# A change to a kernel

A Trainium2 kernel in raw Bass. Each change is traced through the code before it is run; then its result is given, and at the end why.

## The kernel

This version passes the check below. Parts that the changes do not touch are left out, as marked.

~~~python
from contextlib import ExitStack
import numpy as np
import concourse.bass as bass
from concourse import mybir
ALU = mybir.AluOpType
ACT = mybir.ActivationFunctionType
AX = mybir.AxisListType
F32 = mybir.dt.float32
F32R = mybir.dt.float32r
I32 = mybir.dt.int32
P = 128
def build_block(nc, x, Wq, bq, Wk, bk, Wv, bv, Wo, bo, m, router_w, gate_up, down, shared_gate, shared_up,
                shared_down, out):
    B, S, D = x.shape
    HEADS = m.shape[0]
    HD = D // HEADS
    E, _, F2 = gate_up.shape
    F = F2 // 2
    SF = shared_gate.shape[0]
    T = B * S
    NT = T // P
    TB = S // P
    Q = 4
    NQ = NT // Q
    QB = TB // Q
    KC = SF // P
    NG = -(-(NT + E - 1) // Q)
    SLOT_TILES = NG * Q
    SLOTS = SLOT_TILES * P
    QKV = 3 * D
    W = D + 1
    QRING = 2
    RING = 3
    EPS = 1e-5
    EC = 4
    C1 = 5
    ZERO_LOADS = 8
    ZW = SLOT_TILES * W // ZERO_LOADS
    POOL_FINAL = NQ - 4
    POOL_QUADS = 5
    EARLY = NQ - 2
    assert D == P and F == P and QB == 2 and NG == 12 and KC == 4
    x_slots = nc.dram_tensor("x_slots", (SLOTS, W), F32, kind="Internal").ap()
    y_rows = nc.dram_tensor("y_rows", (1 + T + SLOTS, D), F32, kind="Internal").ap()
    x_rows = x.rearrange("b (j p) d -> p (b j) d", p=P)
    out_rows = out.rearrange("b (j p) d -> p (b j) d", p=P)
    with ExitStack() as ctx:
        def sb(name, shape, dt=F32):
            return ctx.enter_context(nc.sbuf_tensor(name, shape, dt))
        def sem(name):
            return ctx.enter_context(nc.semaphore(name))
        xres = sb("xres", [P, NT, D])
        h_rows = sb("h_rows", [P, NT, W])
# ... lines 54 to 62 left out
        ident = sb("ident", [P, P])
        before = sb("before", [P, P])
# ... lines 65 to 67 left out
        rwT = sb("rwT", [P, 2, E], F32R)
        sgT = sb("sgT", [P, 2, SF], F32R)
        suT = sb("suT", [P, 2, SF], F32R)
        sdT = sb("sdT", [P, KC * D])
        w_gu = sb("w_gu", [P, 2, E, F2], F32R)
        w_dn = sb("w_dn", [P, E, D])
# ... lines 74 to 91 left out
        PARTS = (slice(0, Q * EARLY), slice(Q * EARLY, NT))
# ... lines 93 to 99 left out
        with ExitStack() as attention:
            def sb_a(name, shape, dt=F32):
                return attention.enter_context(nc.sbuf_tensor(name, shape, dt))
            w_raw = sb_a("w_raw", [P, 2, EC, F2])
            qkv = sb_a("qkv", [P, QRING, Q, QKV])
            sq = sb_a("sq", [P, Q, 2 * D])
            xT = sb_a("xT", [P, 2, Q * P])
            hT_raw = sb_a("hT_raw", [P, 2, Q * P])
            qT = sb_a("qT", [P, RING, Q * P])
            ss = sb_a("ss", [P, 2, Q, 2 * HEADS])
# ... lines 110 to 117 left out
            m_col = sb_a("m_col", [P, 1])
            m_tmp = sb_a("m_tmp", [P, 4])
            head_mask = sb_a("head_mask", [P, D])
            rw_in = sb_a("rw_in", [E, D])
            sg_in = sb_a("sg_in", [P, KC, D])
            su_in = sb_a("su_in", [P, KC, D])
            sd_in = sb_a("sd_in", [P, SF])
        xgT = sb("xgT", [P, 2, 2, Q * P], F32R)
        e_actT = sb("e_actT", [P, 2, Q * P])
        xg = sb("xg", [P, 2, Q, W])
# ... lines 128 to 133 left out
        bank = [ctx.enter_context(nc.psum_tensor(f"bank{i}", [P, 512], F32)) for i in range(4)]
        pair = ctx.enter_context(nc.psum_tensor("quad_banks", [P, 4, 512], F32))
        ps_xT, ps_qy, ps_vk, ps_log = bank
        ps_y = bank[0:2]
        ps_gT, ps_aT, ps_yg = bank[3], bank[1], bank[2]
        setup_bank = bank[3]
        ld_x = [sem(f"ld_x{c}") for c in range(NQ)]
        ld_we = [sem(f"ld_we{n}") for n in range(E // EC)]
        ld_wd, ld_m = sem("ld_wd"), sem("ld_m")
        ld_b, ld_wo, ld_wa, ld_ws = sem("ld_b"), sem("ld_wo"), sem("ld_wa"), sem("ld_ws")
        we_hi, we_lo = sem("we_hi"), sem("we_lo")
        k_col, k_id, k_pool, k_ids = sem("k_col"), sem("k_id"), sem("k_pool"), sem("k_ids")
        z_done, zero_st = sem("z_done"), sem("zero_st")
        dch = sem("dch")
        ach = sem("ach")
        m_step = sem("m_step")
        var1, std1, rstd1 = sem("var1"), sem("std1"), sem("rstd1")
        center_rdy, wc_mm, wc_rdy, bo_add = sem("center_rdy"), sem("wc_mm"), sem("wc_rdy"), sem("bo_add")
        xT_mm, xT_sb = sem("xT_mm"), sem("xT_sb")
        qkv_mm, qkv_sb, sq_done, ss_done = sem("qkv_mm"), sem("qkv_sb"), sem("sq_done"), sem("ss_done")
        ssum, nrm, rn_rdy = sem("ssum"), sem("nrm"), sem("rn_rdy")
        v_rdy, q_rdy = sem("v_rdy"), sem("q_rdy")
        vk_mm, vkm_rdy, wb_mm, wb_rdy = sem("vk_mm"), sem("vkm_rdy"), sem("wb_mm"), sem("wb_rdy")
        qT_mm, qT_sb, y_mm, x1_rdy = sem("qT_mm"), sem("qT_sb"), sem("y_mm"), sem("x1_rdy")
        var2, std2, rstd2, h_rdy = sem("var2"), sem("std2"), sem("rstd2"), sem("h_rdy")
        su_mm, su_cp, su_lo, log_mm = sem("su_mm"), sem("su_cp"), sem("su_lo"), sem("log_mm")
        hT_hi_rdy, hT_rdy = sem("hT_hi_rdy"), sem("hT_rdy")
        top_rdy, score_rdy, hs_rdy, cnt_rdy, cnt_mm, pos_rdy, eid_rdy = (
            sem("top_rdy"), sem("score_rdy"), sem("hs_rdy"), sem("cnt_rdy"), sem("cnt_mm"), sem("pos_rdy"),
# ... lines 163 to 175 left out
        fin, out_st = sem("fin"), sem("out_st")
        block = ctx.enter_context(nc.Block())
        def tiles(c):
            return range(Q * c, Q * c + Q)
        STEPS = NQ + 3
        SPLIT_STEPS = (2, 4, 6, 8)
        def live(c):
            return 0 <= c < NQ
        def attended(s):
            return [c for c in range(NQ) if min(c + 3, NQ + 1) == s]
        def turned(s):
            return [c for c in range(NQ) if min(c + 4, NQ + 2) == s]
        turns = [("x", 0), ("x", 1)]
        for s in range(1, STEPS):
            turns += [("h", c) for c in turned(s)] + [("x", s + 1)] * live(s + 1)
        turn_no = {turn: n + 1 for n, turn in enumerate(turns)}
        def slots(dram, g):
            return dram[bass.ds(g * (Q * P), Q * P), :].rearrange("(j p) d -> p j d", p=P)
        def gate_up_banks(par):
            return pair[:, 2 * par:2 * par + 2, :].rearrange("p a (b n) -> p (a b) n", b=2)
        def over_groups(step, eng, filler=lambda k: None):
            step(0, 1, (1, 0))
            step(1, 0, (2, 1, 0))
            step(1, 1, (3, 2, 1, 0))
            step(2, 0)
            step(2, 1)
            for i in range(3, NG // 2):
                step(i, 0)
                step(i, 1)
            step(NG // 2, 0, (3, 2, 1))
            filler(0)
            step(NG // 2, 1, (3, 2))
            filler(1)
            step(NG // 2 + 1, 0, (3,))
        @block.sync
        def _(sp):
            for c in range(NQ):
                sp.dma_start(xres[:, Q * c:Q * c + Q, :], x_rows[:, Q * c:Q * c + Q, :]).then_inc(ld_x[c], 16)
                if c == 0:
                    for n, b in enumerate((bq, bk, bv)):
                        sp.dma_start(b_qkv[:, D * n:D * n + D], b.partition_broadcast(P)).then_inc(ld_b, 16)
                if c == 1:
                    sp.dma_start(b_o[:], bo.partition_broadcast(P)).then_inc(ld_wo, 16)
                    sp.dma_start(w_o[:], Wo).then_inc(ld_wo, 16)
            sp.dma_start(sg_in[:], shared_gate.rearrange("(k f) h -> f k h", f=P)).then_inc(ld_ws, 16)
            sp.dma_start(su_in[:], shared_up.rearrange("(k f) h -> f k h", f=P)).then_inc(ld_ws, 16)
            sp.dma_start(sd_in[:], shared_down).then_inc(ld_ws, 16)
            sp.dma_start(rw_in[:], router_w).then_inc(ld_ws, 16)
            sp.wait_ge(z_done, 1)
            rows = x_slots.rearrange("(p r) d -> p (r d)", p=P)
            zeros = w_raw[:, 1].rearrange("p e n -> p (e n)")
            for i in range(ZERO_LOADS):
                sp.dma_start(rows[:, i * ZW:(i + 1) * ZW], zeros[:, 0:ZW]).then_inc(zero_st, 16)
            for n in range(E // EC):
                if n == 1:
                    sp.wait_ge(zero_st, 16 * ZERO_LOADS)
                if n >= 2:
                    sp.wait_ge(we_lo, n - 1)
                e = slice(n * EC, n * EC + EC)
                sp.dma_start(w_raw[:, n % 2], gate_up[e].rearrange("e h f -> h e f")).then_inc(ld_we[n], 16)
            sp.dma_start(w_dn[:], down.rearrange("e f h -> f e h")).then_inc(ld_wd, 16)
            def load_group(g, par):
                sp.dma_start(xg[:, par], slots(x_slots, g)).then_inc(xg_ld[par], 16)
            def experts(i, par, stages=(3, 2, 1, 0)):
                g = i * 2 + par
                if 0 in stages:
                    if not (isinstance(i, int) and g < 2):
                        sp.wait_ge(gT_mm, g - 1)
                        sp.wait_ge(home_rdy, g - 1)
                    load_group(g, par)
            for landed in scat:
                sp.wait_ge(landed, 16 * NT // 2)
            experts(0, 0, (0,))
            over_groups(experts, sp)
            for landed in back:
                sp.wait_ge(landed, 16 * SLOT_TILES // 2)
            y_home = y_rows[1:1 + T, :].rearrange("(j p) d -> p j d", p=P)
            for c in [c for two in zip(range(POOL_FINAL), range(POOL_FINAL, NQ)) for c in two]:
                sp.dma_start(h_rows[:, Q * c:Q * c + Q, 0:D], y_home[:, Q * c:Q * c + Q, :]).then_inc(ld_y[c], 16)
            for c in range(POOL_FINAL):
                sp.wait_ge(fin_pool, c + 1)
                sp.dma_start(out_rows[:, Q * c:Q * c + Q, :], xres[:, Q * c:Q * c + Q, :]).then_inc(out_st, 16)
            sp.wait_ge(out_st, 16 * NQ)
        @block.gpsimd
        def _(pool):
# ... lines 261 to 291 left out
            def scale_heads(c, col, r_col, done):
                pool.wait_ge(rn_rdy, c + 1)
                v = qkv[:, c % QRING, :, col:col + D].rearrange("p j (n d) -> p j n d", d=HD)
                r = rn[:, c % 2, :, r_col:r_col + HEADS].unsqueeze(3).broadcast_to([P, Q, HEADS, HD])
                g.tensor_tensor(v, v, r, ALU.mult).then_inc(done, 1)
            def add_bo(c):
                if c == 0:
                    pool.wait_ge(ld_wo, 16 * 2)
                pool.wait_ge(var1, c + 1)
                pool.wait_ge(xT_mm, turn_no["x", c])
                r = xres[:, Q * c:Q * c + Q, :]
                g.tensor_tensor(r, r, b_o[:].unsqueeze(1).broadcast_to([P, Q, D]), ALU.add).then_inc(bo_add, 1)
            def hT_lo(c):
                pool.wait_ge(hT_hi_rdy, c + 1)
                g.tensor_tensor(hT[:, 1, 512 * c:512 * c + 512], hT_raw[:, c % 2],
                                hT[:, 0, 512 * c:512 * c + 512].bitcast(F32), ALU.subtract).then_inc(hT_rdy, 1)
            def split_lo(n):
                e = slice(n * EC, n * EC + EC)
                pool.wait_ge(we_hi, n + 1)
                g.tensor_tensor(w_gu[:, 1, e, :], w_raw[:, n % 2], w_gu[:, 0, e, :].bitcast(F32), ALU.subtract
                                ).then_inc(we_lo, 1)
            def scale_h(c):
                t = slice(Q * c, Q * c + Q)
                pool.wait_ge(score_rdy, 1)
                pool.wait_ge(xT_mm, turn_no["h", c])
                g.tensor_tensor(h_rows[:, t, 0:D], h_rows[:, t, 0:D], score[:, t].unsqueeze(2).broadcast_to([P, Q, D]),
                                ALU.mult).then_inc(hs_pool, 1)
            for s in range(STEPS):
# ... lines 320 to 342 left out
            for g_no in range(NG):
                pool.wait_ge(home_rdy, g_no + 1)
                pool.wait_ge(yg_rdy, g_no + 1)
                for n in range(Q * g_no, Q * g_no + Q):
                    if n >= 2:
                        pool.wait_ge(back[n % 2], 16 * (n // 2))
                    g.indirect_dma_start(out=y_rows, out_offset=bass.IndirectOffsetOnAxis(ap=home[:, n:n + 1], axis=0),
                                         in_=yg[:, n, :], in_offset=None).then_inc(back[n % 2], 16)
            for c in range(POOL_FINAL):
                pool.wait_ge(ld_y[c], 16)
                pool.wait_ge(y_free, c + 2)
                r = xres[:, Q * c:Q * c + Q, :]
                g.tensor_tensor(r, r, h_rows[:, Q * c:Q * c + Q, 0:D], ALU.add).then_inc(fin_pool, 1)
        @block.scalar
        def _(act):
            a = nc.scalar
            act.dma_start(m_col[:], m.unsqueeze(1).broadcast_to([HEADS, HD])).then_inc(ld_m, 16)
            for dst, src in ((w_qkv[:, 0:D], Wq), (w_qkv[:, D:2 * D], Wk), (w_qkv[:, 2 * D:QKV], Wv)):
                act.dma_start(dst, src).then_inc(ld_wa, 16)
            act.wait_ge(xT_mm, turn_no["x", 0])
            a.copy(xT[:, 0], ps_xT[:]).then_inc(xT_sb, 1)
            act.wait_ge(ld_m, 16)
            act.wait_ge(k_col, 1)
            a.activation(m_tmp[:, 0:1], m_col[:], ACT.Exp, bias=zero_col[:], scale=-1.0).then_inc(ach, 1)
            act.wait_ge(m_step, 1)
            a.activation(m_tmp[:, 3:4], m_tmp[:, 2:3], ACT.Exp, bias=zero_col[:],
                         scale=-float(np.log(S))).then_inc(ach, 1)
            def std(dst, mv, var, done, c):
                t = slice(Q * c, Q * c + Q)
                act.wait_ge(var, c + 1)
                a.activation(dst[:, t], mv[:, t, 1], ACT.Sqrt, bias=eps_col[:], scale=1.0).then_inc(done, 1)
            def norm_h(c):
                act.wait_ge(rstd2, c + 1)
                for t in tiles(c):
                    last = a.activation(h_rows[:, t, 0:D], xres[:, t, :], ACT.Identity, bias=nm2[:, t:t + 1],
                                        scale=rs2[:, t:t + 1])
                last.then_inc(h_rdy, 1)
            def xT_copy(c):
                act.wait_ge(xT_mm, turn_no["x", c])
                if c >= 2:
                    act.wait_ge(qkv_mm, 2 * (c - 1))
                a.copy(xT[:, c % 2], ps_xT[:]).then_inc(xT_sb, 1)
            def hT_hi(c):
                act.wait_ge(xT_mm, turn_no["h", c])
                if c >= 2:
                    act.wait_ge(hT_rdy, c - 1)
                a.copy(hT_raw[:, c % 2], ps_xT[:]).then_inc(xT_sb, 1)
                act.wait_ge(xT_sb, turn_no["h", c])
                a.copy(hT[:, 0, 512 * c:512 * c + 512], hT_raw[:, c % 2]).then_inc(hT_hi_rdy, 1)
            def square(c):
                act.wait_ge(qkv_sb, 2 * (c + 1))
                if c >= 1:
                    act.wait_ge(ss_done, c)
                a.activation(sq[:], qkv[:, c % QRING, :, 0:2 * D], ACT.Square).then_inc(sq_done, 1)
            def head_norms(c):
                act.wait_ge(ssum, c + 1)
                if c >= 2:
                    act.wait_ge(q_rdy, c - 1)
                a.activation(rn[:, c % 2], ss[:, c % 2], ACT.Sqrt).then_inc(nrm, 1)
            def qT_copy(c):
                act.wait_ge(qT_mm, c + 1)
                if c >= RING:
                    act.wait_ge(y_mm, c - RING + 1)
                a.copy(qT[:, c % RING], ps_qy[:]).then_inc(qT_sb, 1)
            def wb_copy(b):
                act.wait_ge(wb_mm, b + 1)
                if b >= 2:
                    act.wait_ge(y_mm, QB * (b - 1))
                a.copy(wb[:, b % 2], ps_vk[:, D:2 * D]).then_inc(wb_rdy, 1)
            def split_hi(n):
                act.wait_ge(ld_we[n], 16)
                a.copy(w_gu[:, 0, n * EC:n * EC + EC, :], w_raw[:, n % 2]).then_inc(we_hi, 1)
            def weights_hi(n):
                act.wait_ge(su_mm, n + 1)
                dst = sdT[:] if n == 2 else (sgT, suT, None, rwT)[n][:, 0]
                a.copy(dst, setup_bank[:, 0:dst.shape[1]]).then_inc(su_cp, 1)
            def take_scores(i):
                act.wait_ge(top_rdy, i + 1)
                a.activation(score[:, PARTS[i]], top[:, PARTS[i]], ACT.Sigmoid).then_inc(score_rdy, 1)
            def silu_shared(c, k):
                n = c * KC + k
                act.wait_ge(s_gu_mm, n + 1)
                a.activation(sg_act[:, k % 2], pair[:, 2 * (k % 2)], ACT.Silu).then_inc(s_silu, 1)
            act.wait_ge(wc_mm, 1)
            a.copy(w_c[:], pair[:, 0, 0:QKV]).then_inc(wc_rdy, 1)
            std(rs1, mv1, var1, std1, 0)
            xT_copy(1)
            for s in range(STEPS):
                if live(s + 1):
                    std(rs1, mv1, var1, std1, s + 1)
                if s in SPLIT_STEPS:
                    split_hi(SPLIT_STEPS.index(s))
                for c in turned(s):
                    hT_hi(c)
                if 1 <= s < 5:
                    weights_hi(s - 1)
                if live(s):
                    square(s)
                if live(s - 1):
                    qT_copy(s - 1)
                if attended(s):
                    std(rs2, mv2, var2, std2, attended(s)[0])
                if s >= 1 and live(s + 1):
                    xT_copy(s + 1)
                if live(s):
                    head_norms(s)
                if attended(s):
# ... lines 450 to 458 left out
            take_scores(0)
            take_scores(1)
            act.wait_ge(score_rdy, 2)
            act.wait_ge(xT_mm, 2 * NQ)
            for t in range(Q * POOL_QUADS, NT):
                row = h_rows[:, t, 0:D]
                a.activation(row, row, ACT.Copy, scale=score[:, t:t + 1]).then_inc(hs_rdy, 1)
            silu_shared(0, 3)
            def shared(lo, hi):
                if lo > 0:
                    for k in range(2, KC):
                        silu_shared(lo, k)
                for c in range(lo + 1, hi):
                    for k in range(KC):
                        silu_shared(c, k)
                if hi < NQ:
                    experts(0, 0, (0,))
            def experts(i, par, stages=(3, 2, 1, 0)):
                g = i * 2 + par
                if 0 in stages:
                    act.wait_ge(gT_mm, g + 1)
                    a.copy(xgT[:, par, 0], ps_gT[:]).then_inc(gT_hi, 1)
                if 1 in stages:
                    act.wait_ge(e_gu_mm, g)
                    a.activation(eg_act[:, (par - 1) % 2], gate_up_banks((par - 1) % 2)[:, :, 0:F],
                                 ACT.Silu).then_inc(e_silu, 1)
                if 3 in stages:
                    act.wait_ge(e_dn_mm, g - 2)
                    a.copy(yg[:, bass.ds((g - 3) * Q, Q), :], ps_yg[:].rearrange("p (j d) -> p j d", d=D)
                           ).then_inc(yg_rdy, 1)
            shared(0, C1)
            over_groups(experts, act, lambda k: silu_shared(C1, k))
            shared(C1, NQ)
            for c in range(POOL_FINAL, NQ):
                act.wait_ge(fin, c - POOL_FINAL + 1)
                act.dma_start(out_rows[:, Q * c:Q * c + Q, :], xres[:, Q * c:Q * c + Q, :]).then_inc(out_st, 16)
        @block.vector
        def _(dve):
            v = nc.vector
# ... lines 498 to 502 left out
            def stats(c, st, mv, done):
                for t in tiles(c):
                    last = v.bn_stats(st[:, t, :], xres[:, t, :])
                link(last)
                for t in tiles(c):
                    last = v.bn_aggr(mv[:, t, :], st[:, t, :])
                last.then_inc(done, 1)
# ... lines 510 to 521 left out
                                       op1=ALU.mult).then_inc(rstd2, 1)
            def take_qkv(c):
                if c == 0:
                    dve.wait_ge(ld_b, 16 * 3)
                dve.wait_ge(rstd1, c + 1)
                if c >= QRING:
                    dve.wait_ge(qT_mm, c - QRING + 1)
                    dve.wait_ge(vk_mm, c - QRING + 1)
                for j, t in enumerate(tiles(c)):
                    if j % 2 == 0:
                        dve.wait_ge(qkv_mm, 2 * c + j // 2 + 1)
                    last = v.scalar_tensor_tensor(out=qkv[:, c % QRING, j, :], in0=pair[:, j, 0:QKV],
                                                  scalar=rs1[:, t:t + 1], in1=b_qkv[:], op0=ALU.mult, op1=ALU.add)
                    if j % 2:
                        last.then_inc(qkv_sb, 1)
            def head_sums(c):
                dve.wait_ge(sq_done, c + 1)
                if c >= 2:
                    dve.wait_ge(nrm, c - 1)
                v.tensor_reduce(ss[:, c % 2], sq[:].rearrange("p j (n d) -> p j n d", d=HD), AX.X, ALU.add
                                ).then_inc(ss_done, 1)
                dve.wait_ge(ss_done, c + 1)
                v.tensor_scalar(ss[:, c % 2], ss[:, c % 2], 1e-24, None, ALU.max).then_inc(ssum, 1)
# ... lines 545 to 547 left out
            def mask_vk(b):
                dve.wait_ge(vk_mm, QB * (b + 1))
                if b >= 2:
                    dve.wait_ge(wb_mm, b - 1)
                v.tensor_tensor(vkm[:, b % 2], ps_vk[:, 0:D], head_mask[:], ALU.mult).then_inc(vkm_rdy, 1)
            def add_attn(c):
                dve.wait_ge(y_mm, c + 1)
                dve.wait_ge(bo_add, c + 1)
                r = xres[:, Q * c:Q * c + Q, :]
                v.tensor_tensor(r, ps_qy[:].rearrange("p (j d) -> p j d", d=D), r, ALU.add).then_inc(x1_rdy, 1)
                dve.wait_ge(x1_rdy, c + 1)
                stats(c, st2, mv2, var2)
            def weights_lo(n):
                dve.wait_ge(su_cp, n + 1)
                w = (sgT, suT, None, rwT)[n]
                v.tensor_tensor(w[:, 1], setup_bank[:, 0:w.shape[2]], w[:, 0].bitcast(F32), ALU.subtract
                                ).then_inc(su_lo, 1)
            def act_shared(c, k):
                dve.wait_ge(s_silu, c * KC + k + 1)
                if not (isinstance(c, int) and c == 0 and k < 2):
                    dve.wait_ge(s_dn_mm, c * KC + k - 1)
                v.tensor_tensor(s_act[:, k % 2], pair[:, 2 * (k % 2) + 1], sg_act[:, k % 2], ALU.mult
                                ).then_inc(s_act_rdy, 1)
            dve.wait_ge(k_id, 1)
            v.tensor_scalar(center[:], ident[:], -1.0 / D, None, ALU.add).then_inc(center_rdy, 1)
            x_stats(0)
            dve.wait_ge(ach, 1)
# ... lines 575 to 578 left out
            for s in range(STEPS):
# ... lines 580 to 586 left out
                    add_attn(attended(s)[0])
                if live(s - 1) and (s - 1) % 2:
                    mask_vk((s - 1) // 2)
                if s in (1, 2, 4):
                    weights_lo(s - 1)
                if live(s):
                    head_sums(s)
# ... lines 594 to 668 left out
            def shared(lo, hi):
                if lo > 0:
                    for k in range(2, KC):
                        act_shared(lo, k)
                for c in range(lo + 1, hi):
                    act_shared(c, 0)
                    act_shared(c, 1)
                    act_shared(c, 2)
                    add_shared(c - 1)
                    act_shared(c, 3)
                if hi < NQ:
                    dve.wait_ge(k_ids, 2)
                    experts(0, 0, (0,))
                else:
                    for c in range(POOL_FINAL, NQ - 1):
                        add_experts(c)
                add_shared(hi - 1)
# ... lines 686 to 709 left out
        def _(pe):
            te = nc.tensor
            pe.wait_ge(k_id, 1)
            def center_weights():
                pe.wait_ge(center_rdy, 1)
                pe.wait_ge(ld_wa, 16 * 3)
                te.matmul(pair[:, 0, 0:QKV], center[:], w_qkv[:], start=True, stop=True).then_inc(wc_mm, 1)
            def turn(src, kind, c):
                n = turn_no[kind, c]
                if kind == "x":
                    pe.wait_ge(ld_x[c], 16)
                else:
                    pe.wait_ge(h_rdy, c + 1)
                if n > 1:
                    pe.wait_ge(xT_sb, n - 1)
                for j, t in enumerate(tiles(c)):
                    last = te.transpose(ps_xT[:, P * j:P * j + P], src[:, t, 0:D], ident[:])
                last.then_inc(xT_mm, 1)
            def project(c):
                if c == 0:
                    pe.wait_ge(wc_rdy, 1)
                pe.wait_ge(xT_sb, turn_no["x", c])
                for j in range(Q):
                    if j % 2 == 0 and c >= 1:
                        pe.wait_ge(qkv_sb, 2 * (c - 1) + j // 2 + 1)
                    last = te.matmul(pair[:, j, 0:QKV], xT[:, c % 2, P * j:P * j + P], w_c[:], start=True, stop=True)
                    if j % 2:
                        last.then_inc(qkv_mm, 1)
            def v_by_k(c):
                b, h = divmod(c, QB)
                if h == 0 and b >= 1:
                    pe.wait_ge(wb_rdy, b)
                pe.wait_ge(v_rdy, c + 1)
                for j in range(Q):
                    last = te.matmul(ps_vk[:, 0:D], qkv[:, c % QRING, j, 2 * D:QKV], qkv[:, c % QRING, j, D:2 * D],
                                     start=(h == 0 and j == 0), stop=(h == QB - 1 and j == Q - 1))
                last.then_inc(vk_mm, 1)
            def fold_wo(b):
                if b == 0:
                    pe.wait_ge(ld_wo, 16 * 2)
                pe.wait_ge(vkm_rdy, b + 1)
                te.matmul(ps_vk[:, D:2 * D], vkm[:, b % 2], w_o[:], start=True, stop=True).then_inc(wb_mm, 1)
            def turn_q(c):
                pe.wait_ge(q_rdy, c + 1)
                if c >= 2:
                    pe.wait_ge(x1_rdy, c - 1)
                if c >= 1:
                    pe.wait_ge(qT_sb, c)
                for j in range(Q):
                    last = te.transpose(ps_qy[:, P * j:P * j + P], qkv[:, c % QRING, j, 0:D], ident[:])
                last.then_inc(qT_mm, 1)
            def attend(c):
                pe.wait_ge(qT_sb, min(c + 2, NQ))
                pe.wait_ge(wb_rdy, c // QB + 1)
                if c >= 1:
                    pe.wait_ge(x1_rdy, c)
                for j in range(Q):
                    last = te.matmul(ps_qy[:, P * j:P * j + P], qT[:, c % RING, P * j:P * j + P], wb[:, c // QB % 2],
                                     start=True, stop=True)
                last.then_inc(y_mm, 1)
            def split_product(out, lhs, rhs):
                te.matmul(out, lhs[:, 0], rhs[:, 0], start=True, stop=False)
                te.matmul(out, lhs[:, 0], rhs[:, 1], start=False, stop=False)
                return te.matmul(out, lhs[:, 1], rhs[:, 0], start=False, stop=True)
            def route(c):
# ... lines 775 to 777 left out
                for t in tiles(c):
                    last = split_product(ps_log[:, E * t:E * t + E], hT[:, :, P * t:P * t + P], rwT)
                last.then_inc(log_mm, 1)
            def turn_weights(n):
                if n == 0:
                    pe.wait_ge(ld_ws, 16 * 4)
                else:
                    pe.wait_ge(su_cp, n)
                    pe.wait_ge(su_lo, min(n, 2))
                if n == 3:
                    last = te.transpose(setup_bank[:, 0:E], rw_in[:], ident[0:E, 0:E])
                else:
                    for k in range(KC):
                        src = (sg_in[:, k, :], su_in[:, k, :], sd_in[:, P * k:P * k + P])[n]
                        last = te.transpose(setup_bank[:, P * k:P * k + P], src, ident[:])
                last.then_inc(su_mm, 1)
            def gate_up_shared(c, k):
                n = c * KC + k
                if not (isinstance(c, int) and n < 2):
                    pe.wait_ge(s_act_rdy, n - 1)
                h = hT[:, :, bass.ds(c * 512, 512)]
                split_product(pair[:, 2 * (k % 2)], sgT[:, :, P * k:P * k + P], h)
                split_product(pair[:, 2 * (k % 2) + 1], suT[:, :, P * k:P * k + P], h).then_inc(s_gu_mm, 1)
            def down_shared(c, k):
                pe.wait_ge(s_act_rdy, c * KC + k + 1)
                if k == 0:
                    pe.wait_ge(y_free, max(c, 1))
                for j in range(Q):
                    here = slice(P * j, P * j + P)
                    last = te.matmul(ps_y[c % 2][:, here], s_act[:, k % 2, here], sdT[:, D * k:D * k + D],
                                     start=(k == 0 and j == 0), stop=(k == KC - 1 and j == Q - 1))
                last.then_inc(s_dn_mm, 1)
            turn(xres, "x", 0)
            turn(xres, "x", 1)
            center_weights()
            for s in range(STEPS):
                if live(s):
                    project(s)
                for c in attended(s):
                    attend(c)
                    if c == NQ - 2:
                        turn(h_rows, "h", c - 1)
                if s == NQ + 1:
                    pe.wait_ge(qkv_sb, 2 * NQ)
                    gate_up_shared(0, 0)
                else:
                    for c in turned(s):
                        turn(h_rows, "h", c)
                    if s == NQ + 2:
                        gate_up_shared(0, 1)
                if live(s - 1):
                    v_by_k(s - 1)
                    turn_q(s - 1)
                if s >= 1 and live(s + 1):
                    turn(xres, "x", s + 1)
                if s < 4:
                    turn_weights(s)
                if s == NQ:
                    fold_wo(NQ // QB - 1)
                for c in turned(s):
                    if c == 0:
                        pe.wait_ge(su_lo, 3)
                    route(c)
                if live(s) and s >= 1 and (s - 1) % 2:
# ... lines 842 to 849 left out
            def shared(lo, hi):
                if lo > 0:
                    for k in range(2, KC):
                        gate_up_shared(lo, k)
                        down_shared(lo, k - 2)
                for c in range(lo + 1, hi):
                    gate_up_shared(c, 0)
                    down_shared(c - 1, KC - 2)
                    gate_up_shared(c, 1)
                    down_shared(c - 1, KC - 1)
                    gate_up_shared(c, 2)
                    down_shared(c, 0)
                    gate_up_shared(c, 3)
                    down_shared(c, 1)
                if hi < NQ:
                    experts(0, 0, (0,))
                down_shared(hi - 1, KC - 2)
                down_shared(hi - 1, KC - 1)
# ... lines 868 to 911 left out
            pe.wait_ge(we_lo, E // EC)
            pe.wait_ge(ld_wd, 16)
            over_groups(experts, pe, lambda k: gate_up_shared(C1, k))
            shared(C1, NQ)
_INS = ["L0_attn_x", "L0_attn_Wq", "L0_attn_bq", "L0_attn_Wk", "L0_attn_bk", "L0_attn_Wv", "L0_attn_bv", "L0_attn_Wo",
        "L0_attn_bo", "L0_attn_m", "L0_ffn_router_w", "L0_ffn_gate_up_proj", "L0_ffn_down_proj",
        "L0_ffn_shared_gate_w", "L0_ffn_shared_up_w", "L0_ffn_shared_down_w"]
def kernel(**inputs):
    import concourse.bacc as bacc
    from concourse.bass_utils import run_bass_kernel_spmd
    nc = bacc.Bacc("TRN2", target_bir_lowering=False, num_devices=1)
    arrays = {name: np.ascontiguousarray(inputs[name]) for name in _INS}
    args = [nc.dram_tensor(name, a.shape, F32, kind="ExternalInput").ap() for name, a in arrays.items()]
    out = nc.dram_tensor("out", arrays["L0_attn_x"].shape, F32, kind="ExternalOutput").ap()
    build_block(nc, *args, out)
    return run_bass_kernel_spmd(nc, [arrays], core_ids=[0]).results[0]["out"]
~~~

## The check

Each version is built for the chip and then run in the instruction-level simulator with its race detector on. The run must end, and the outputs must be finite and agree with the reference within bounds. A version can fail by a data race, a semaphore race, a deadlock, NaN or inf, wrong values, a read of memory that it has not written, or a refusal by the build. The simulator fills memory that was never written with NaN and refuses most reads of bytes that still belong to an earlier tile. The race detector takes semaphore waits and drains, with what follows from them, as order. Queue order serves between TensorE's matmuls and transposes, except in the row-tile case below; on another engine it does not order a compute instruction's write after an earlier compute instruction's read, whatever the distance. It also counts as data races, when nothing orders them, two engines on one PSUM bank and 32-partition quadrant, reads included; two matmuls from different row tiles of one tiling mode into one bank and quadrant; and two Pool instructions in which different Q7 cores both read or both write the same 16 partitions, the cores being counted from each operand's start partition. A wait on an engine's compute instruction covers its earlier compute instructions. Most reads of SBUF or PSUM bytes last written under another tensor's name are refused, padding included.

## Change 1, to the kernel above

~~~diff
--- before.py
+++ after.py
@@ -9,16 +9,15 @@
 F32R = mybir.dt.float32r
 I32 = mybir.dt.int32
 P = 128
-def build_block(nc, x, Wq, bq, Wk, bk, Wv, bv, Wo, bo, m, router_w, gate_up, down, shared_gate, shared_up,
-                shared_down, out):
-    B, S, D = x.shape
+def build_block(nc, S, x, x_t, w_in, b_in, Wo, bo, m, router_t, gate_up, down, shared_gate, shared_up, shared_down,
+                out):
+    _, NT, D = x.shape
     HEADS = m.shape[0]
     HD = D // HEADS
-    E, _, F2 = gate_up.shape
+    _, E, F2 = gate_up.shape
     F = F2 // 2
-    SF = shared_gate.shape[0]
-    T = B * S
-    NT = T // P
+    SF = shared_gate.shape[1]
+    T = NT * P
     TB = S // P
     Q = 4
     NQ = NT // Q
@@ -42,8 +41,6 @@
     assert D == P and F == P and QB == 2 and NG == 12 and KC == 4
     x_slots = nc.dram_tensor("x_slots", (SLOTS, W), F32, kind="Internal").ap()
     y_rows = nc.dram_tensor("y_rows", (1 + T + SLOTS, D), F32, kind="Internal").ap()
-    x_rows = x.rearrange("b (j p) d -> p (b j) d", p=P)
-    out_rows = out.rearrange("b (j p) d -> p (b j) d", p=P)
     with ExitStack() as ctx:
         def sb(name, shape, dt=F32):
             return ctx.enter_context(nc.sbuf_tensor(name, shape, dt))
@@ -103,7 +100,7 @@
             w_raw = sb_a("w_raw", [P, 2, EC, F2])
             qkv = sb_a("qkv", [P, QRING, Q, QKV])
             sq = sb_a("sq", [P, Q, 2 * D])
-            xT = sb_a("xT", [P, 2, Q * P])
+            xT = sb_a("xT", [P, T])
             hT_raw = sb_a("hT_raw", [P, 2, Q * P])
             qT = sb_a("qT", [P, RING, Q * P])
             ss = sb_a("ss", [P, 2, Q, 2 * HEADS])
@@ -118,10 +115,9 @@
             m_col = sb_a("m_col", [P, 1])
             m_tmp = sb_a("m_tmp", [P, 4])
             head_mask = sb_a("head_mask", [P, D])
-            rw_in = sb_a("rw_in", [E, D])
-            sg_in = sb_a("sg_in", [P, KC, D])
-            su_in = sb_a("su_in", [P, KC, D])
-            sd_in = sb_a("sd_in", [P, SF])
+            rw_in = sb_a("rw_in", [P, E])
+            sg_in = sb_a("sg_in", [P, SF])
+            su_in = sb_a("su_in", [P, SF])
         xgT = sb("xgT", [P, 2, 2, Q * P], F32R)
         e_actT = sb("e_actT", [P, 2, Q * P])
         xg = sb("xg", [P, 2, Q, W])
@@ -136,11 +132,11 @@
         ps_xT, ps_qy, ps_vk, ps_log = bank
         ps_y = bank[0:2]
         ps_gT, ps_aT, ps_yg = bank[3], bank[1], bank[2]
-        setup_bank = bank[3]
         ld_x = [sem(f"ld_x{c}") for c in range(NQ)]
+        ld_xt = [sem(f"ld_xt{c}") for c in range(NQ)]
         ld_we = [sem(f"ld_we{n}") for n in range(E // EC)]
         ld_wd, ld_m = sem("ld_wd"), sem("ld_m")
-        ld_b, ld_wo, ld_wa, ld_ws = sem("ld_b"), sem("ld_wo"), sem("ld_wa"), sem("ld_ws")
+        ld_b, ld_wo, ld_wa, ld_ws, ld_sd = sem("ld_b"), sem("ld_wo"), sem("ld_wa"), sem("ld_ws"), sem("ld_sd")
         we_hi, we_lo = sem("we_hi"), sem("we_lo")
         k_col, k_id, k_pool, k_ids = sem("k_col"), sem("k_id"), sem("k_pool"), sem("k_ids")
         z_done, zero_st = sem("z_done"), sem("zero_st")
@@ -149,14 +145,14 @@
         m_step = sem("m_step")
         var1, std1, rstd1 = sem("var1"), sem("std1"), sem("rstd1")
         center_rdy, wc_mm, wc_rdy, bo_add = sem("center_rdy"), sem("wc_mm"), sem("wc_rdy"), sem("bo_add")
-        xT_mm, xT_sb = sem("xT_mm"), sem("xT_sb")
+        hT_mm, hT_sb = sem("hT_mm"), sem("hT_sb")
         qkv_mm, qkv_sb, sq_done, ss_done = sem("qkv_mm"), sem("qkv_sb"), sem("sq_done"), sem("ss_done")
         ssum, nrm, rn_rdy = sem("ssum"), sem("nrm"), sem("rn_rdy")
         v_rdy, q_rdy = sem("v_rdy"), sem("q_rdy")
         vk_mm, vkm_rdy, wb_mm, wb_rdy = sem("vk_mm"), sem("vkm_rdy"), sem("wb_mm"), sem("wb_rdy")
         qT_mm, qT_sb, y_mm, x1_rdy = sem("qT_mm"), sem("qT_sb"), sem("y_mm"), sem("x1_rdy")
         var2, std2, rstd2, h_rdy = sem("var2"), sem("std2"), sem("rstd2"), sem("h_rdy")
-        su_mm, su_cp, su_lo, log_mm = sem("su_mm"), sem("su_cp"), sem("su_lo"), sem("log_mm")
+        su_cp, su_lo, log_mm = sem("su_cp"), sem("su_lo"), sem("log_mm")
         hT_hi_rdy, hT_rdy = sem("hT_hi_rdy"), sem("hT_rdy")
         top_rdy, score_rdy, hs_rdy, cnt_rdy, cnt_mm, pos_rdy, eid_rdy = (
             sem("top_rdy"), sem("score_rdy"), sem("hs_rdy"), sem("cnt_rdy"), sem("cnt_mm"), sem("pos_rdy"),
@@ -185,10 +181,6 @@
             return [c for c in range(NQ) if min(c + 3, NQ + 1) == s]
         def turned(s):
             return [c for c in range(NQ) if min(c + 4, NQ + 2) == s]
-        turns = [("x", 0), ("x", 1)]
-        for s in range(1, STEPS):
-            turns += [("h", c) for c in turned(s)] + [("x", s + 1)] * live(s + 1)
-        turn_no = {turn: n + 1 for n, turn in enumerate(turns)}
         def slots(dram, g):
             return dram[bass.ds(g * (Q * P), Q * P), :].rearrange("(j p) d -> p j d", p=P)
         def gate_up_banks(par):
@@ -210,17 +202,18 @@
         @block.sync
         def _(sp):
             for c in range(NQ):
-                sp.dma_start(xres[:, Q * c:Q * c + Q, :], x_rows[:, Q * c:Q * c + Q, :]).then_inc(ld_x[c], 16)
+                sp.dma_start(xres[:, Q * c:Q * c + Q, :], x[:, Q * c:Q * c + Q, :]).then_inc(ld_x[c], 16)
+                sp.dma_start(xT[:, 512 * c:512 * c + 512], x_t[:, 512 * c:512 * c + 512]).then_inc(ld_xt[c], 16)
                 if c == 0:
-                    for n, b in enumerate((bq, bk, bv)):
-                        sp.dma_start(b_qkv[:, D * n:D * n + D], b.partition_broadcast(P)).then_inc(ld_b, 16)
+                    sp.dma_start(b_qkv[:], b_in.partition_broadcast(P)).then_inc(ld_b, 16)
                 if c == 1:
                     sp.dma_start(b_o[:], bo.partition_broadcast(P)).then_inc(ld_wo, 16)
                     sp.dma_start(w_o[:], Wo).then_inc(ld_wo, 16)
-            sp.dma_start(sg_in[:], shared_gate.rearrange("(k f) h -> f k h", f=P)).then_inc(ld_ws, 16)
-            sp.dma_start(su_in[:], shared_up.rearrange("(k f) h -> f k h", f=P)).then_inc(ld_ws, 16)
-            sp.dma_start(sd_in[:], shared_down).then_inc(ld_ws, 16)
-            sp.dma_start(rw_in[:], router_w).then_inc(ld_ws, 16)
+                if c == 2:
+                    sp.dma_start(sg_in[:], shared_gate).then_inc(ld_ws, 16)
+                    sp.dma_start(su_in[:], shared_up).then_inc(ld_ws, 16)
+                    sp.dma_start(rw_in[:], router_t).then_inc(ld_ws, 16)
+            sp.dma_start(sdT[:], shared_down).then_inc(ld_sd, 16)
             sp.wait_ge(z_done, 1)
             rows = x_slots.rearrange("(p r) d -> p (r d)", p=P)
             zeros = w_raw[:, 1].rearrange("p e n -> p (e n)")
@@ -232,8 +225,8 @@
                 if n >= 2:
                     sp.wait_ge(we_lo, n - 1)
                 e = slice(n * EC, n * EC + EC)
-                sp.dma_start(w_raw[:, n % 2], gate_up[e].rearrange("e h f -> h e f")).then_inc(ld_we[n], 16)
-            sp.dma_start(w_dn[:], down.rearrange("e f h -> f e h")).then_inc(ld_wd, 16)
+                sp.dma_start(w_raw[:, n % 2], gate_up[:, e]).then_inc(ld_we[n], 16)
+            sp.dma_start(w_dn[:], down).then_inc(ld_wd, 16)
             def load_group(g, par):
                 sp.dma_start(xg[:, par], slots(x_slots, g)).then_inc(xg_ld[par], 16)
             def experts(i, par, stages=(3, 2, 1, 0)):
@@ -254,7 +247,7 @@
                 sp.dma_start(h_rows[:, Q * c:Q * c + Q, 0:D], y_home[:, Q * c:Q * c + Q, :]).then_inc(ld_y[c], 16)
             for c in range(POOL_FINAL):
                 sp.wait_ge(fin_pool, c + 1)
-                sp.dma_start(out_rows[:, Q * c:Q * c + Q, :], xres[:, Q * c:Q * c + Q, :]).then_inc(out_st, 16)
+                sp.dma_start(out[:, Q * c:Q * c + Q, :], xres[:, Q * c:Q * c + Q, :]).then_inc(out_st, 16)
             sp.wait_ge(out_st, 16 * NQ)
         @block.gpsimd
         def _(pool):
@@ -298,7 +291,6 @@
                 if c == 0:
                     pool.wait_ge(ld_wo, 16 * 2)
                 pool.wait_ge(var1, c + 1)
-                pool.wait_ge(xT_mm, turn_no["x", c])
                 r = xres[:, Q * c:Q * c + Q, :]
                 g.tensor_tensor(r, r, b_o[:].unsqueeze(1).broadcast_to([P, Q, D]), ALU.add).then_inc(bo_add, 1)
             def hT_lo(c):
@@ -313,7 +305,7 @@
             def scale_h(c):
                 t = slice(Q * c, Q * c + Q)
                 pool.wait_ge(score_rdy, 1)
-                pool.wait_ge(xT_mm, turn_no["h", c])
+                pool.wait_ge(hT_mm, c + 1)
                 g.tensor_tensor(h_rows[:, t, 0:D], h_rows[:, t, 0:D], score[:, t].unsqueeze(2).broadcast_to([P, Q, D]),
                                 ALU.mult).then_inc(hs_pool, 1)
             for s in range(STEPS):
@@ -356,11 +348,8 @@
         @block.scalar
         def _(act):
             a = nc.scalar
+            act.dma_start(w_qkv[:], w_in).then_inc(ld_wa, 16)
             act.dma_start(m_col[:], m.unsqueeze(1).broadcast_to([HEADS, HD])).then_inc(ld_m, 16)
-            for dst, src in ((w_qkv[:, 0:D], Wq), (w_qkv[:, D:2 * D], Wk), (w_qkv[:, 2 * D:QKV], Wv)):
-                act.dma_start(dst, src).then_inc(ld_wa, 16)
-            act.wait_ge(xT_mm, turn_no["x", 0])
-            a.copy(xT[:, 0], ps_xT[:]).then_inc(xT_sb, 1)
             act.wait_ge(ld_m, 16)
             act.wait_ge(k_col, 1)
             a.activation(m_tmp[:, 0:1], m_col[:], ACT.Exp, bias=zero_col[:], scale=-1.0).then_inc(ach, 1)
@@ -377,17 +366,12 @@
                     last = a.activation(h_rows[:, t, 0:D], xres[:, t, :], ACT.Identity, bias=nm2[:, t:t + 1],
                                         scale=rs2[:, t:t + 1])
                 last.then_inc(h_rdy, 1)
-            def xT_copy(c):
-                act.wait_ge(xT_mm, turn_no["x", c])
-                if c >= 2:
-                    act.wait_ge(qkv_mm, 2 * (c - 1))
-                a.copy(xT[:, c % 2], ps_xT[:]).then_inc(xT_sb, 1)
             def hT_hi(c):
-                act.wait_ge(xT_mm, turn_no["h", c])
+                act.wait_ge(hT_mm, c + 1)
                 if c >= 2:
                     act.wait_ge(hT_rdy, c - 1)
-                a.copy(hT_raw[:, c % 2], ps_xT[:]).then_inc(xT_sb, 1)
-                act.wait_ge(xT_sb, turn_no["h", c])
+                a.copy(hT_raw[:, c % 2], ps_xT[:]).then_inc(hT_sb, 1)
+                act.wait_ge(hT_sb, c + 1)
                 a.copy(hT[:, 0, 512 * c:512 * c + 512], hT_raw[:, c % 2]).then_inc(hT_hi_rdy, 1)
             def square(c):
                 act.wait_ge(qkv_sb, 2 * (c + 1))
@@ -413,9 +397,9 @@
                 act.wait_ge(ld_we[n], 16)
                 a.copy(w_gu[:, 0, n * EC:n * EC + EC, :], w_raw[:, n % 2]).then_inc(we_hi, 1)
             def weights_hi(n):
-                act.wait_ge(su_mm, n + 1)
-                dst = sdT[:] if n == 2 else (sgT, suT, None, rwT)[n][:, 0]
-                a.copy(dst, setup_bank[:, 0:dst.shape[1]]).then_inc(su_cp, 1)
+                if n == 0:
+                    act.wait_ge(ld_ws, 16 * 3)
+                a.copy((sgT, suT, rwT)[n][:, 0], (sg_in, su_in, rw_in)[n][:]).then_inc(su_cp, 1)
             def take_scores(i):
                 act.wait_ge(top_rdy, i + 1)
                 a.activation(score[:, PARTS[i]], top[:, PARTS[i]], ACT.Sigmoid).then_inc(score_rdy, 1)
@@ -426,7 +410,6 @@
             act.wait_ge(wc_mm, 1)
             a.copy(w_c[:], pair[:, 0, 0:QKV]).then_inc(wc_rdy, 1)
             std(rs1, mv1, var1, std1, 0)
-            xT_copy(1)
             for s in range(STEPS):
                 if live(s + 1):
                     std(rs1, mv1, var1, std1, s + 1)
@@ -434,7 +417,7 @@
                     split_hi(SPLIT_STEPS.index(s))
                 for c in turned(s):
                     hT_hi(c)
-                if 1 <= s < 5:
+                if 1 <= s < 4:
                     weights_hi(s - 1)
                 if live(s):
                     square(s)
@@ -442,8 +425,6 @@
                     qT_copy(s - 1)
                 if attended(s):
                     std(rs2, mv2, var2, std2, attended(s)[0])
-                if s >= 1 and live(s + 1):
-                    xT_copy(s + 1)
                 if live(s):
                     head_norms(s)
                 if attended(s):
@@ -459,7 +440,7 @@
             take_scores(0)
             take_scores(1)
             act.wait_ge(score_rdy, 2)
-            act.wait_ge(xT_mm, 2 * NQ)
+            act.wait_ge(hT_mm, NQ)
             for t in range(Q * POOL_QUADS, NT):
                 row = h_rows[:, t, 0:D]
                 a.activation(row, row, ACT.Copy, scale=score[:, t:t + 1]).then_inc(hs_rdy, 1)
@@ -491,7 +472,7 @@
             shared(C1, NQ)
             for c in range(POOL_FINAL, NQ):
                 act.wait_ge(fin, c - POOL_FINAL + 1)
-                act.dma_start(out_rows[:, Q * c:Q * c + Q, :], xres[:, Q * c:Q * c + Q, :]).then_inc(out_st, 16)
+                act.dma_start(out[:, Q * c:Q * c + Q, :], xres[:, Q * c:Q * c + Q, :]).then_inc(out_st, 16)
         @block.vector
         def _(dve):
             v = nc.vector
@@ -559,8 +540,8 @@
                 stats(c, st2, mv2, var2)
             def weights_lo(n):
                 dve.wait_ge(su_cp, n + 1)
-                w = (sgT, suT, None, rwT)[n]
-                v.tensor_tensor(w[:, 1], setup_bank[:, 0:w.shape[2]], w[:, 0].bitcast(F32), ALU.subtract
+                w = (sgT, suT, rwT)[n]
+                v.tensor_tensor(w[:, 1], (sg_in, su_in, rw_in)[n][:], w[:, 0].bitcast(F32), ALU.subtract
                                 ).then_inc(su_lo, 1)
             def act_shared(c, k):
                 dve.wait_ge(s_silu, c * KC + k + 1)
@@ -587,7 +568,7 @@
                     add_attn(attended(s)[0])
                 if live(s - 1) and (s - 1) % 2:
                     mask_vk((s - 1) // 2)
-                if s in (1, 2, 4):
+                if 1 <= s < 4:
                     weights_lo(s - 1)
                 if live(s):
                     head_sums(s)
@@ -712,27 +693,23 @@
             pe.wait_ge(k_id, 1)
             def center_weights():
                 pe.wait_ge(center_rdy, 1)
-                pe.wait_ge(ld_wa, 16 * 3)
+                pe.wait_ge(ld_wa, 16)
                 te.matmul(pair[:, 0, 0:QKV], center[:], w_qkv[:], start=True, stop=True).then_inc(wc_mm, 1)
-            def turn(src, kind, c):
-                n = turn_no[kind, c]
-                if kind == "x":
-                    pe.wait_ge(ld_x[c], 16)
-                else:
-                    pe.wait_ge(h_rdy, c + 1)
-                if n > 1:
-                    pe.wait_ge(xT_sb, n - 1)
+            def turn_h(c):
+                pe.wait_ge(h_rdy, c + 1)
+                if c > 0:
+                    pe.wait_ge(hT_sb, c)
                 for j, t in enumerate(tiles(c)):
-                    last = te.transpose(ps_xT[:, P * j:P * j + P], src[:, t, 0:D], ident[:])
-                last.then_inc(xT_mm, 1)
+                    last = te.transpose(ps_xT[:, P * j:P * j + P], h_rows[:, t, 0:D], ident[:])
+                last.then_inc(hT_mm, 1)
             def project(c):
                 if c == 0:
                     pe.wait_ge(wc_rdy, 1)
-                pe.wait_ge(xT_sb, turn_no["x", c])
+                pe.wait_ge(ld_xt[c], 16)
                 for j in range(Q):
                     if j % 2 == 0 and c >= 1:
                         pe.wait_ge(qkv_sb, 2 * (c - 1) + j // 2 + 1)
-                    last = te.matmul(pair[:, j, 0:QKV], xT[:, c % 2, P * j:P * j + P], w_c[:], start=True, stop=True)
+                    last = te.matmul(pair[:, j, 0:QKV], xT[:, P * (Q * c + j):P * (Q * c + j + 1)], w_c[:], start=True, stop=True)
                     if j % 2:
                         last.then_inc(qkv_mm, 1)
             def v_by_k(c):
@@ -778,19 +755,6 @@
                 for t in tiles(c):
                     last = split_product(ps_log[:, E * t:E * t + E], hT[:, :, P * t:P * t + P], rwT)
                 last.then_inc(log_mm, 1)
-            def turn_weights(n):
-                if n == 0:
-                    pe.wait_ge(ld_ws, 16 * 4)
-                else:
-                    pe.wait_ge(su_cp, n)
-                    pe.wait_ge(su_lo, min(n, 2))
-                if n == 3:
-                    last = te.transpose(setup_bank[:, 0:E], rw_in[:], ident[0:E, 0:E])
-                else:
-                    for k in range(KC):
-                        src = (sg_in[:, k, :], su_in[:, k, :], sd_in[:, P * k:P * k + P])[n]
-                        last = te.transpose(setup_bank[:, P * k:P * k + P], src, ident[:])
-                last.then_inc(su_mm, 1)
             def gate_up_shared(c, k):
                 n = c * KC + k
                 if not (isinstance(c, int) and n < 2):
@@ -800,6 +764,8 @@
                 split_product(pair[:, 2 * (k % 2) + 1], suT[:, :, P * k:P * k + P], h).then_inc(s_gu_mm, 1)
             def down_shared(c, k):
                 pe.wait_ge(s_act_rdy, c * KC + k + 1)
+                if isinstance(c, int) and c == 0 and k == 0:
+                    pe.wait_ge(ld_sd, 16)
                 if k == 0:
                     pe.wait_ge(y_free, max(c, 1))
                 for j in range(Q):
@@ -807,8 +773,6 @@
                     last = te.matmul(ps_y[c % 2][:, here], s_act[:, k % 2, here], sdT[:, D * k:D * k + D],
                                      start=(k == 0 and j == 0), stop=(k == KC - 1 and j == Q - 1))
                 last.then_inc(s_dn_mm, 1)
-            turn(xres, "x", 0)
-            turn(xres, "x", 1)
             center_weights()
             for s in range(STEPS):
                 if live(s):
@@ -816,22 +780,18 @@
                 for c in attended(s):
                     attend(c)
                     if c == NQ - 2:
-                        turn(h_rows, "h", c - 1)
+                        turn_h(c - 1)
                 if s == NQ + 1:
                     pe.wait_ge(qkv_sb, 2 * NQ)
                     gate_up_shared(0, 0)
                 else:
                     for c in turned(s):
-                        turn(h_rows, "h", c)
+                        turn_h(c)
                     if s == NQ + 2:
                         gate_up_shared(0, 1)
                 if live(s - 1):
                     v_by_k(s - 1)
                     turn_q(s - 1)
-                if s >= 1 and live(s + 1):
-                    turn(xres, "x", s + 1)
-                if s < 4:
-                    turn_weights(s)
                 if s == NQ:
                     fold_wo(NQ // QB - 1)
                 for c in turned(s):
@@ -913,15 +873,31 @@
             pe.wait_ge(ld_wd, 16)
             over_groups(experts, pe, lambda k: gate_up_shared(C1, k))
             shared(C1, NQ)
-_INS = ["L0_attn_x", "L0_attn_Wq", "L0_attn_bq", "L0_attn_Wk", "L0_attn_bk", "L0_attn_Wv", "L0_attn_bv", "L0_attn_Wo",
-        "L0_attn_bo", "L0_attn_m", "L0_ffn_router_w", "L0_ffn_gate_up_proj", "L0_ffn_down_proj",
-        "L0_ffn_shared_gate_w", "L0_ffn_shared_up_w", "L0_ffn_shared_down_w"]
+_INS = ["L0_attn_x", "x_t", "w_in", "b_in", "L0_attn_Wo", "L0_attn_bo", "L0_attn_m", "router_t", "gate_up", "down",
+        "shared_gate", "shared_up", "shared_down"]
+def _laid_out(inputs):
+    B, S, D = inputs["L0_attn_x"].shape
+    a = {name: np.asarray(value) for name, value in inputs.items()}
+    rows = a["L0_attn_x"].reshape(B * S, D)
+    a["L0_attn_x"] = rows.reshape(-1, P, D).transpose(1, 0, 2)
+    a["x_t"] = rows.T
+    a["w_in"] = np.concatenate([a["L0_attn_W" + n] for n in "qkv"], 1)
+    a["b_in"] = np.concatenate([a["L0_attn_b" + n] for n in "qkv"])
+    a["router_t"] = a["L0_ffn_router_w"].T
+    a["gate_up"] = a["L0_ffn_gate_up_proj"].transpose(1, 0, 2)
+    a["down"] = a["L0_ffn_down_proj"].transpose(1, 0, 2)
+    a["shared_gate"] = a["L0_ffn_shared_gate_w"].T
+    a["shared_up"] = a["L0_ffn_shared_up_w"].T
+    a["shared_down"] = a["L0_ffn_shared_down_w"].T.reshape(-1, P, D).transpose(1, 0, 2).reshape(P, -1)
+    return {name: np.ascontiguousarray(a[name]) for name in _INS}
 def kernel(**inputs):
     import concourse.bacc as bacc
     from concourse.bass_utils import run_bass_kernel_spmd
     nc = bacc.Bacc("TRN2", target_bir_lowering=False, num_devices=1)
-    arrays = {name: np.ascontiguousarray(inputs[name]) for name in _INS}
+    B, S, D = inputs["L0_attn_x"].shape
+    arrays = _laid_out(inputs)
     args = [nc.dram_tensor(name, a.shape, F32, kind="ExternalInput").ap() for name, a in arrays.items()]
     out = nc.dram_tensor("out", arrays["L0_attn_x"].shape, F32, kind="ExternalOutput").ap()
-    build_block(nc, *args, out)
-    return run_bass_kernel_spmd(nc, [arrays], core_ids=[0]).results[0]["out"]
+    build_block(nc, S, *args, out)
+    laid = run_bass_kernel_spmd(nc, [arrays], core_ids=[0]).results[0]["out"]
+    return np.ascontiguousarray(np.asarray(laid).transpose(1, 0, 2)).reshape(B, S, D)
~~~

### Trace

**Step 1. The diff, hunk by hunk.**
- Signature: `S` passed in; `x` is [P, NT, D]; `_, E, F2 = gate_up.shape`; `SF = shared_gate.shape[1]`; `T = NT * P`. `x_rows` and `out_rows` go.
- SBUF: `xT` becomes [P, T]; `rw_in` [P, E]; `sg_in`, `su_in` [P, SF]; `sd_in` goes.
- PSUM: `setup_bank` (bank 3) goes.
- Semaphores: `ld_xt[c]` and `ld_sd` new; `xT_mm`/`xT_sb` become `hT_mm`/`hT_sb`; `su_mm` goes; `turn_no` goes.
- sync: loads `xT` slices; one DMA for `b_qkv`; `ld_ws` loads move to c == 2 and are three; `sdT` loaded by DMA; `gate_up`, `down` and `out` in laid-out form.
- gpsimd: `add_bo` loses its `xT_mm` wait; `scale_h` waits `hT_mm`.
- scalar: one `w_qkv` DMA; the xT copies go; `hT_hi` is recounted; `weights_hi` copies from SBUF for three n.
- vector: `weights_lo` reads SBUF, at s = 1, 2, 3.
- tensor: `ld_wa` wait becomes 16; `turn` becomes `turn_h`; `project` waits `ld_xt[c]`; `turn_weights` goes; `down_shared` waits `ld_sd`.
- Host: `_laid_out`, and the output is transposed back.

**Step 2. Sizes and host layouts.** NG == 12 and QB == 2 give S = 1024. With NT = 32 and E = 16 (a fitting pair, the input shapes not being printed), NG = ceil(47 / 4) = 12, so T = 4096 and NQ = 8. `x_t = rows.T` puts token t*128+p at column t*128+p, the column the old transpose gave. `shared_down` on the host is [f, k*D+h] = W[h, k*P+f], as the old transposes of `sd_in` gave. `gate_up` and `down` use transpose(1, 0, 2), matching "e h f -> h e f" and "e f h -> f e h". The output goes back through the same axis swap. `_INS` follows the argument order. The layouts agree.

**Step 3. Does `project` read loaded bytes?** `sp.dma_start(xT[:, 512 * c:512 * c + 512], ...)` increments `ld_xt[c]` by 16, and `pe.wait_ge(ld_xt[c], 16)` precedes the matmuls. For c = 0, j = 0..3 the columns are 0..511; for c = 7 they are 3584..4095. There is one semaphore per chunk, and the Trainium skill's DMA page says only the full 16 means that all data landed. Closed for c = 0, a middle c and c = 7.

**Step 4. `add_bo` without the PE wait.** It writes `xres` after `var1 >= c+1`. The former PE reader of that chunk, `turn(xres, "x", c)`, is removed with the wait. The remaining earlier reader is `bn_stats` on the vector engine, followed by the increment of `var1`. `x_stats` is left out, so its own wait on `ld_x` is not visible and is not judged.

**Step 5. Counts of `hT_mm` and `hT_sb`.** PE turns at s = 4..8 run c = 0..4; at s = 9 `attend(6)` is followed by `turn_h(5)`; at s = 10, c = 6 and 7. The order is monotone. `turn_h(c)` waits `hT_sb >= c`, and ACT makes c+1 with `hT_hi(c)`. `hT_hi(7)` waits `hT_mm >= 8`, reached by the eighth turn. The last user, `act.wait_ge(hT_mm, NQ)`, asks for 8 of 8. Nothing is left over.

**Step 6. Weight splits.** `ld_ws` receives 3 × 16 = 48, and `weights_hi(0)` waits 48. `su_cp` goes 1, 2, 3 at s = 1, 2, 3. `weights_lo(n)` waits `su_cp >= n+1`, so its reads of `sg_in` follow the loads through ACT. `route(0)` at s = 4 waits `su_lo >= 3`, which three calls supply. Bank 3 has no setup writer or reader any more. This agrees.

**Step 7. Who writes `sdT` before its first read?** The DMA increments `ld_sd` by 16 and `down_shared(0, 0)` waits 16. Its call lies in omitted lines; later calls follow on the same PE queue. No fault is visible.

**Step 8. The two merged loads.** `w_qkv`: one DMA, +16 on `ld_wa`; the wait was edited from `16 * 3` to `pe.wait_ge(ld_wa, 16)`. These match.

`b_qkv`: before, the loop `for n, b in enumerate((bq, bk, bv))` gave 3 × 16 = 48 on `ld_b`. Now the only line is `sp.dma_start(b_qkv[:], b_in.partition_broadcast(P)).then_inc(ld_b, 16)`, executed at c == 0, for a total of 16. Is the consumer edited too? `take_qkv` holds `if c == 0: dve.wait_ge(ld_b, 16 * 3)`, and no hunk of the diff reaches it: the vector hunks touch only `weights_lo` and the range of s that calls it. The wait still asks for 48.

Does anything else increment `ld_b`? The printed lines show no other increment. In the old code the three DMAs met 48 exactly. The value stops at 16, so the wait never passes.

**Step 9. What follows from the stall.** The vector engine stops in `take_qkv(0)`, before any `qkv_sb` increment. PE `project(1)` waits `qkv_sb >= 1`, and ACT `square(0)` waits `qkv_sb >= 2`. Neither can advance. `sp.wait_ge(out_st, 16 * NQ)` is never met either. No schedule escapes, because the missing 32 counts have no source.

**Step 10. Remaining places.** `xT` grows by 12 KiB, while `sd_in` (2 KiB) and most of `rw_in` go. The full total includes omitted declarations and cannot be formed; the visible large tensors leave room. The shift also moves which attention buffers later tensors overlay. Those accesses come largely after the stall, and the declarations that decide them are omitted.

**Step 11. Weighing.** Layouts, `xT` loads, recounted turns and weight splits close on printed lines. The certain fault is `dve.wait_ge(ld_b, 16 * 3)` against a single +16, met in the first step of the main loop on every schedule. The possible aliasing questions come later and are not established. The forecast is that the run stops with the vector engine waiting on `ld_b` for ever.

Verdict before the run: it deadlocks (chance of passing: 3 in 100).

### Result

The version deadlocked.

~~~text
DeadlockException: Deadlock detected!
simulate(): machine quiescent with 46 timeline(s) still parked — deadlock:
  core 0 I-1079: parked on SemWait { wait: SyncWait { sync_type: semaphore, id: 122, ant_name: Some("ld_b"), wait_mode: sem_ge_imm, wait_value: Some(48), wait_reg: None }, receive_overhead_ns: 11 }
  core 0 I-171: parked on SemWait { wait: SyncWait { sync_type: semaphore, id: 153, ant_name: Some("rn_rdy"), wait_mode: sem_ge_imm, wait_value: Some(1), wait_reg: None }, receive_overhead_ns: 35 }
  core 0 I-1761: parked on SemWait { wait: SyncWait { sync_type: semaphore, id: 148, ant_name: Some("qkv_sb"), wait_mode: sem_ge_imm, wait_value: Some(1), wait_reg: None }, receive_overhead_ns: 29 }
[cut]
~~~

## Trying a fix

Step 8 found this fault. The message's `ld_b`, `wait_value: Some(48)`, is `take_qkv(0)`'s `16 * 3`, against 16 from the merged load. `qkv_sb` at 1 is the parked `project(1)` of step 9; `rn_rdy` at 1 also follows. The message is cut after three waits.

~~~diff
--- before.py
+++ after.py
@@ -504,5 +504,5 @@
             def take_qkv(c):
                 if c == 0:
-                    dve.wait_ge(ld_b, 16 * 3)
+                    dve.wait_ge(ld_b, 16)
                 dve.wait_ge(rstd1, c + 1)
                 if c >= QRING:
~~~

The wait now asks for 16, the full increment of the one DMA that fills all of `b_qkv`, so it passes only after the data has landed. The counts of `ld_wa`, `ld_wo`, `ld_ws` and `ld_sd` match their loads, and the patch takes no space. The risk is a second fault that the stall hid: the larger `xT` shifts the attention buffers under later tensors, and left-out lines decide that order. A pass is the likelier outcome. Chance of passing: 77 in 100.

The patched version passed the check.

The patched version passes, which confirms that the count was the fault and that the forecast's doubt about shifted buffers comes to nothing in the simulator; it was not run on a chip. The patch cures the fault, adds no order and gives up nothing of the change. The increment of `rn_rdy` is in left-out lines, but the pass with only the wait on `ld_b` changed bears out the try's remark that its stall also follows. The printed waits show no other place to mend.

## Why change 1 failed

The rule comes from the code and from how a semaphore counts: a wait must not ask for more than its increments can add up to. Before the change, three bias DMAs of 16 each met the wait exactly. The Trainium skill's DMA page supports 16 for the single load, since only the full increment means that all its data landed. A chip would hang too, because the missing counts have no source there either (not run).

The trace in hindsight. The forecast was right, and steps 8 and 9 decided it. A recount agrees: `ld_ws` gets 3 × 16 = 48, `hT_mm` eight turns, `su_cp` three increments. The shapes in step 2 (NT = 32, E = 16) were an inferred fitting pair, not printed. S = 1024 fits too, but step 2 says too much in deriving it from the asserts: `QB == 2` alone lets `TB` be 8 to 11, and `NG == 12` does not fix S. Steps 4, 7 and 10 left doubts on omitted lines: `x_stats`, the first `down_shared` call and the aliasing of attention buffers. The failing run stopped too early to settle them, but the patched version passed with only the wait changed, so in the simulator none of them fails.

To carry over. When several DMAs that increment one semaphore are merged into one, check every wait on that semaphore, on every engine, against the new total; here `ld_wa` and `ld_ws` were recounted and `ld_b` was not.
